# Four-corner summation of the gathered deformable-convolution samples on the vector engine, with its semaphore counts

A Trainium2 kernel in raw Bass, reviewed for correctness before it was run.

## The reference

~~~python
import numpy as np
import jax
import jax.numpy as jnp
def _softmax(x, axis=-1):
    return jax.nn.softmax(x, axis=axis)
def _gelu(x):
    return jax.nn.gelu(x, approximate=True)
def _silu(x):
    return jax.nn.silu(x)
def _sigmoid(x):
    return jax.nn.sigmoid(x)
def _layernorm(x, axis=-1, eps=1e-05):
    m = jnp.mean(x, axis=axis, keepdims=True)
    v = jnp.var(x, axis=axis, keepdims=True)
    return (x - m) / jnp.sqrt(v + eps)
def _scatter_add(tgt, idx, src, axis=0):
    return tgt.at[idx].add(src)
def _segment_sum(src, seg, n):
    return jax.ops.segment_sum(src, seg, n)
kernel_name = 'mk_conv_preact_d2_conv_nchw64_r2_24f79a'
def setup_inputs(seed: int=0):
    np.random.seed(seed)
    _w = jnp.asarray
    def _rec_inputs():
        import jax
        import jax.numpy as jnp
        _gk = jax.random.key(seed)
        x = -0.0002091 + 1 * jax.random.normal(jax.random.fold_in(_gk, 1), (32, 32, 56, 56), jnp.float32)
        return x
    x = _rec_inputs()
    def _L0_conv_setup():
        import jax, jax.numpy as jnp
        import numpy as np
        A_LEVELS = 15.0
        BN_EPS = 1e-05
        def quant_act_4bit(x):
            c = jnp.clip(x, 0.0, 1.0)
            q = jnp.round(c * A_LEVELS) / A_LEVELS
            return c + jax.lax.stop_gradient(q - c)
        def binarize_w(w):
            alpha = jnp.mean(jnp.abs(w))
            b = jnp.sign(w) * alpha
            return w + jax.lax.stop_gradient(b - w)
        key = jax.random.key(seed)
        k1, k2, k3, k4 = jax.random.split(key, 4)
        x = jax.random.normal(k1, (32, 32, 56, 56), dtype=jnp.float32)
        w = jax.random.normal(k2, (32, 32, 3, 3), dtype=jnp.float32) * 0.05
        gamma = jnp.ones((32,), dtype=jnp.float32)
        beta = jnp.zeros((32,), dtype=jnp.float32)
        bn_mean = jax.random.normal(k3, (32,), dtype=jnp.float32) * 0.1
        bn_var = jax.random.uniform(k4, (32,), dtype=jnp.float32) + 0.5
        return {'x': x, 'w': w, 'gamma': gamma, 'beta': beta, 'bn_mean': bn_mean, 'bn_var': bn_var}
    _L0_conv_all = _L0_conv_setup()
    _L0_conv_in = {k: v for k, v in _L0_conv_all.items() if k in ('w', 'gamma', 'beta', 'bn_mean', 'bn_var')}
    del _L0_conv_all
    def _L1_conv_setup():
        import jax, jax.numpy as jnp
        import numpy as np
        KS = 3
        def conv2d(x, w, pad, stride=1):
            return jax.lax.conv_general_dilated(x, w, (stride, stride), [(pad, pad), (pad, pad)], dimension_numbers=('NCHW', 'OIHW', 'NCHW'))
        def deform_conv(x, wp, bp, wc):
            b, c, h, w = x.shape
            N = KS * KS
            offset = conv2d(x, wp, 1) + bp[None, :, None, None]
            xpad = jnp.pad(x, ((0, 0), (0, 0), (1, 1), (1, 1)))
            Hp, Wp = (h + 2, w + 2)
            rng = jnp.arange(-(KS - 1) // 2, (KS - 1) // 2 + 1, dtype=x.dtype)
            pnx, pny = jnp.meshgrid(rng, rng, indexing='ij')
            p_n = jnp.concatenate([pnx.reshape(-1), pny.reshape(-1)])
            p0x = jnp.broadcast_to(jnp.arange(1, h + 1, dtype=x.dtype)[:, None], (h, w))
            p0y = jnp.broadcast_to(jnp.arange(1, w + 1, dtype=x.dtype)[None, :], (h, w))
            p0 = jnp.concatenate([jnp.broadcast_to(p0x, (N, h, w)), jnp.broadcast_to(p0y, (N, h, w))], 0)
            p = p0[None] + p_n[None, :, None, None] + offset
            p = jnp.transpose(p, (0, 2, 3, 1))
            qf = jax.lax.stop_gradient(jnp.floor(p))
            qltx = jnp.clip(qf[..., :N], 0, Hp - 1)
            qlty = jnp.clip(qf[..., N:], 0, Wp - 1)
            qrbx = jnp.clip(qf[..., :N] + 1, 0, Hp - 1)
            qrby = jnp.clip(qf[..., N:] + 1, 0, Wp - 1)
            px = jnp.clip(p[..., :N], 0, Hp - 1)
            py = jnp.clip(p[..., N:], 0, Wp - 1)
            g_lt = (1 + (qltx - px)) * (1 + (qlty - py))
            g_rb = (1 - (qrbx - px)) * (1 - (qrby - py))
            g_lb = (1 + (qltx - px)) * (1 - (qrby - py))
            g_rt = (1 - (qrbx - px)) * (1 + (qlty - py))
            xflat = xpad.reshape(b, c, Hp * Wp)
            def gather(qx, qy):
                idx = (qx.astype(jnp.int32) * Wp + qy.astype(jnp.int32)).reshape(b, 1, -1)
                idx = jnp.broadcast_to(idx, (b, c, idx.shape[-1]))
                return jnp.take_along_axis(xflat, idx, axis=2).reshape(b, c, h, w, N)
            xo = g_lt[:, None] * gather(qltx, qlty) + g_rb[:, None] * gather(qrbx, qrby) + g_lb[:, None] * gather(qltx, qrby) + g_rt[:, None] * gather(qrbx, qlty)
            xo = xo.reshape(b, c, h, w, KS, KS).transpose(0, 1, 2, 4, 3, 5).reshape(b, c, h * KS, w * KS)
            return conv2d(xo, wc, 1, stride=KS)
        key = jax.random.key(seed)
        B, C, H, W = (4, 32, 128, 128)
        DIM, S0 = (32, 5)
        ks = jax.random.split(key, 14)
        s = 0.02
        inp = {'x': jax.random.normal(ks[0], (B, C, H, W), jnp.float32), 'wp_a': jax.random.normal(ks[1], (2 * KS * KS, C, 3, 3), jnp.float32) * s, 'bp_a': jnp.zeros((2 * KS * KS,), jnp.float32), 'wc_a': jax.random.normal(ks[2], (C, C, KS, KS), jnp.float32) * s, 'w1_a': jax.random.normal(ks[3], (C, C, 1, 1), jnp.float32) * s, 'b1_a': jax.random.normal(ks[4], (C,), jnp.float32) * s, 'wp_p': jax.random.normal(ks[5], (2 * KS * KS, C, 3, 3), jnp.float32) * s, 'bp_p': jnp.zeros((2 * KS * KS,), jnp.float32), 'wc_p': jax.random.normal(ks[6], (C, C, KS, KS), jnp.float32) * s, 'w1_p': jax.random.normal(ks[7], (C, C, 1, 1), jnp.float32) * s, 'b1_p': jax.random.normal(ks[8], (C,), jnp.float32) * s, 'w0': jax.random.normal(ks[9], (DIM, C, S0, S0), jnp.float32) * s, 'b0': jax.random.normal(ks[10], (DIM,), jnp.float32) * s}
        return inp
    _L1_conv_all = _L1_conv_setup()
    _L1_conv_in = {k: v for k, v in _L1_conv_all.items() if k in ('wp_a', 'bp_a', 'wc_a', 'w1_a', 'b1_a', 'wp_p', 'bp_p', 'wc_p', 'w1_p', 'b1_p', 'w0', 'b0')}
    del _L1_conv_all
    return {'x': x, 'L0_conv_w': _L0_conv_in['w'], 'L0_conv_gamma': _L0_conv_in['gamma'], 'L0_conv_beta': _L0_conv_in['beta'], 'L0_conv_bn_mean': _L0_conv_in['bn_mean'], 'L0_conv_bn_var': _L0_conv_in['bn_var'], 'L1_conv_wp_a': _L1_conv_in['wp_a'], 'L1_conv_bp_a': _L1_conv_in['bp_a'], 'L1_conv_wc_a': _L1_conv_in['wc_a'], 'L1_conv_w1_a': _L1_conv_in['w1_a'], 'L1_conv_b1_a': _L1_conv_in['b1_a'], 'L1_conv_wp_p': _L1_conv_in['wp_p'], 'L1_conv_bp_p': _L1_conv_in['bp_p'], 'L1_conv_wc_p': _L1_conv_in['wc_p'], 'L1_conv_w1_p': _L1_conv_in['w1_p'], 'L1_conv_b1_p': _L1_conv_in['b1_p'], 'L1_conv_w0': _L1_conv_in['w0'], 'L1_conv_b0': _L1_conv_in['b0']}
def reference(x, L0_conv_w, L0_conv_gamma, L0_conv_beta, L0_conv_bn_mean, L0_conv_bn_var, L1_conv_wp_a, L1_conv_bp_a, L1_conv_wc_a, L1_conv_w1_a, L1_conv_b1_a, L1_conv_wp_p, L1_conv_bp_p, L1_conv_wc_p, L1_conv_w1_p, L1_conv_b1_p, L1_conv_w0, L1_conv_b0):
    import jax
    import jax.numpy as jnp
    def _L0_conv_ref(x, w, gamma, beta, bn_mean, bn_var):
        import jax, jax.numpy as jnp
        import numpy as np
        A_LEVELS = 15.0
        BN_EPS = 1e-05
        def quant_act_4bit(x):
            c = jnp.clip(x, 0.0, 1.0)
            q = jnp.round(c * A_LEVELS) / A_LEVELS
            return c + jax.lax.stop_gradient(q - c)
        def binarize_w(w):
            alpha = jnp.mean(jnp.abs(w))
            b = jnp.sign(w) * alpha
            return w + jax.lax.stop_gradient(b - w)
        aq = quant_act_4bit(x)
        wq = binarize_w(w)
        y = jax.lax.conv_general_dilated(aq, wq, window_strides=(1, 1), padding=((1, 1), (1, 1)), dimension_numbers=('NCHW', 'OIHW', 'NCHW'))
        inv = gamma / jnp.sqrt(bn_var + BN_EPS)
        y = y * inv[None, :, None, None] + (beta - bn_mean * inv)[None, :, None, None]
        return jax.nn.relu(y)
    def _L1_conv_ref(x, wp_a, bp_a, wc_a, w1_a, b1_a, wp_p, bp_p, wc_p, w1_p, b1_p, w0, b0):
        import jax, jax.numpy as jnp
        import numpy as np
        KS = 3
        def conv2d(x, w, pad, stride=1):
            return jax.lax.conv_general_dilated(x, w, (stride, stride), [(pad, pad), (pad, pad)], dimension_numbers=('NCHW', 'OIHW', 'NCHW'))
        def deform_conv(x, wp, bp, wc):
            b, c, h, w = x.shape
            N = KS * KS
            offset = conv2d(x, wp, 1) + bp[None, :, None, None]
            xpad = jnp.pad(x, ((0, 0), (0, 0), (1, 1), (1, 1)))
            Hp, Wp = (h + 2, w + 2)
            rng = jnp.arange(-(KS - 1) // 2, (KS - 1) // 2 + 1, dtype=x.dtype)
            pnx, pny = jnp.meshgrid(rng, rng, indexing='ij')
            p_n = jnp.concatenate([pnx.reshape(-1), pny.reshape(-1)])
            p0x = jnp.broadcast_to(jnp.arange(1, h + 1, dtype=x.dtype)[:, None], (h, w))
            p0y = jnp.broadcast_to(jnp.arange(1, w + 1, dtype=x.dtype)[None, :], (h, w))
            p0 = jnp.concatenate([jnp.broadcast_to(p0x, (N, h, w)), jnp.broadcast_to(p0y, (N, h, w))], 0)
            p = p0[None] + p_n[None, :, None, None] + offset
            p = jnp.transpose(p, (0, 2, 3, 1))
            qf = jax.lax.stop_gradient(jnp.floor(p))
            qltx = jnp.clip(qf[..., :N], 0, Hp - 1)
            qlty = jnp.clip(qf[..., N:], 0, Wp - 1)
            qrbx = jnp.clip(qf[..., :N] + 1, 0, Hp - 1)
            qrby = jnp.clip(qf[..., N:] + 1, 0, Wp - 1)
            px = jnp.clip(p[..., :N], 0, Hp - 1)
            py = jnp.clip(p[..., N:], 0, Wp - 1)
            g_lt = (1 + (qltx - px)) * (1 + (qlty - py))
            g_rb = (1 - (qrbx - px)) * (1 - (qrby - py))
            g_lb = (1 + (qltx - px)) * (1 - (qrby - py))
            g_rt = (1 - (qrbx - px)) * (1 + (qlty - py))
            xflat = xpad.reshape(b, c, Hp * Wp)
            def gather(qx, qy):
                idx = (qx.astype(jnp.int32) * Wp + qy.astype(jnp.int32)).reshape(b, 1, -1)
                idx = jnp.broadcast_to(idx, (b, c, idx.shape[-1]))
                return jnp.take_along_axis(xflat, idx, axis=2).reshape(b, c, h, w, N)
            xo = g_lt[:, None] * gather(qltx, qlty) + g_rb[:, None] * gather(qrbx, qrby) + g_lb[:, None] * gather(qltx, qrby) + g_rt[:, None] * gather(qrbx, qlty)
            xo = xo.reshape(b, c, h, w, KS, KS).transpose(0, 1, 2, 4, 3, 5).reshape(b, c, h * KS, w * KS)
            return conv2d(xo, wc, 1, stride=KS)
        H, W = (x.shape[2], x.shape[3])
        xf = jnp.fft.rfft2(x, axes=(2, 3))
        amp = jnp.abs(xf)
        pha = jnp.angle(xf)
        amp3 = deform_conv(amp, wp_a, bp_a, wc_a)
        amp1 = conv2d(amp, w1_a, 0) + b1_a[None, :, None, None]
        pha3 = deform_conv(pha, wp_p, bp_p, wc_p)
        pha1 = conv2d(pha, w1_p, 0) + b1_p[None, :, None, None]
        eps = 1e-08
        real_13 = amp1 * jnp.cos(pha3) + eps
        imag_31 = amp3 * jnp.sin(pha1) + eps
        real_31 = amp3 * jnp.cos(pha1) + eps
        imag_13 = amp1 * jnp.sin(pha3) + eps
        out_c = real_13 + real_31 + 1j * (imag_31 + imag_13) + eps
        xr = jnp.abs(jnp.fft.irfft2(out_c, s=(H, W), axes=(2, 3)))
        s0 = w0.shape[2]
        return conv2d(xr, w0, s0 // 2) + b0[None, :, None, None]
    def _gn(v, G=32, eps=1e-05):
        B_, C_, H_, W_ = v.shape
        g = v.reshape(B_, G, C_ // G, H_, W_)
        m = jnp.mean(g, axis=(2, 3, 4), keepdims=True)
        s = jnp.var(g, axis=(2, 3, 4), keepdims=True)
        return ((g - m) / jnp.sqrt(s + eps)).reshape(v.shape)
    def _ln_c(v, eps=1e-06):
        m = jnp.mean(v, axis=1, keepdims=True)
        s = jnp.var(v, axis=1, keepdims=True)
        return (v - m) / jnp.sqrt(s + eps)
    def _ln_t(v, eps=1e-05):
        m = jnp.mean(v, axis=-1, keepdims=True)
        s = jnp.var(v, axis=-1, keepdims=True)
        return (v - m) / jnp.sqrt(s + eps)
    def _to_tokens(v):
        B_, C_, H_, W_ = v.shape
        return v.reshape(B_, C_, H_ * W_).transpose(0, 2, 1)
    def _from_tokens(t, like):
        B_, C_, H_, W_ = like.shape
        return t.transpose(0, 2, 1).reshape(B_, C_, H_, W_)
    x = x + _L0_conv_ref(_gn(x), L0_conv_w, L0_conv_gamma, L0_conv_beta, L0_conv_bn_mean, L0_conv_bn_var)
    x = x + _L1_conv_ref(_gn(x), L1_conv_wp_a, L1_conv_bp_a, L1_conv_wc_a, L1_conv_w1_a, L1_conv_b1_a, L1_conv_wp_p, L1_conv_bp_p, L1_conv_wc_p, L1_conv_w1_p, L1_conv_b1_p, L1_conv_w0, L1_conv_b0)
    return x
_drawn_inputs = setup_inputs
def setup_inputs(seed=0):
    import zlib
    import numpy as np
    out = dict(_drawn_inputs(seed))
    spreads = {'L0_conv_gamma': (1.0, 0.2),
     'L0_conv_beta': (0.0, 0.1),
     'L1_conv_bp_a': (0.0, 0.8),
     'L1_conv_bp_p': (0.0, 0.8)}
    factors = {'L1_conv_b1_a': 200.0,
     'L1_conv_wp_p': 3.833,
     'L1_conv_wc_p': 3.268,
     'L1_conv_w1_p': 2.897,
     'L1_conv_b1_p': 34.634,
     'L1_conv_b0': 2.711}
    for name, (base, spread) in spreads.items():
        noise = np.random.default_rng([zlib.crc32(name.encode()), seed]).standard_normal(out[name].shape)
        drawn = base * np.exp(spread * noise) if base else spread * noise
        out[name] = jnp.asarray(drawn.astype(out[name].dtype))
    for name, factor in factors.items():
        out[name] = (out[name] * factor).astype(out[name].dtype)
    return out
~~~

## The kernel before

This version passed the check below.

Parts that the change does not touch are left out, as marked.

~~~python
import numpy as np
import concourse.bass as bass
from concourse import mybir
from contextlib import ExitStack
F32 = mybir.dt.float32
BF16 = mybir.dt.bfloat16
U32 = mybir.dt.uint32
ALU = mybir.AluOpType
ACT = mybir.ActivationFunctionType
AX = mybir.AxisListType
B, C, H, W = 32, 32, 56, 56
KW = W // 2 + 1
IMG = H * W
TAPS = 9
NB = 2
QB = 4
NQ = B // QB
PB = 2
PH = PB * H
ZP = 60
SPX = H * KW
SAMPLED, ORDER = 2, (0, 1, 3, 2)
SB, SBC = 1, 7
SC = SB * SBC
SN = SBC * H
SUNITS = NB * SB * TAPS
SR = 3
QPX = (QB - 1) * SPX + H * (KW - SC)
T = -(-QPX // 128)
NK = NB * T
SLOTS = 6
NU = NK // SLOTS
assert NK % SLOTS == 0
HALF = SLOTS // 2
OFF = 2 * TAPS
PT = OFF + C
PTP = 64
ROW = KW * C
TX, TY = H + 1, KW + 1
CELLS = TX * TY
CELL = 4 * C
CG = 4
NG = C // CG
RB = 7
RFILLS = H // RB
RPX = RB * W
CFILLS = RFILLS // 2
EPS_GN = 1e-5
EPS_SPEC = 1e-8
LEVELS = 15.0
MAGIC = float(2 ** 23)
PI = float(np.pi)
TWO_PI_HI = 6.28125
TWO_PI_LO = float(2 * np.pi - 6.28125)
PI_BELOW = 3.1415925
KWG = -(-KW // 4)
O_COLS = [0, 7, 14, 22, KW]
OFILLS = len(O_COLS) - 1
WCOLS = W + 1
W_CUTS = [round(i * WCOLS / 16) for i in range(17)]
FAR = -2.0 ** 100
OWN = {0: [("index1", 0)]}
BACK = {0: [("back0", 0)], 1: [("back0", 1)], 2: [("back0", 2)], 3: [("back0", 3), ("back1", 0)],
        4: [("back1", 1)], 5: [("back1", 2)], 6: [("back1", 3)]}
FRONT = {7: [("l0", 0), ("l0", 1)], 8: [("fft0", 0)], 9: [("fft0", 1)], 10: [("fft0", 2)], 11: [("fft0", 3)],
         12: [("fft1", 0)], 13: [("fft1", 1), ("fft1", 2)], 14: [("index0", 0)], 15: [("fft1", 3)]}
UNITS = (0, 2, 2, 0, 2, 2, 1, 1, 1, 1, 2, 1, 1, 0, 1, 1)
assert sum(UNITS) == SUNITS and sum(UNITS[:14]) >= SUNITS // 2
PROLOGUE = [("l0", 0), ("l0", 1), ("fft0", 0), ("fft0", 1), ("fft0", 2), ("fft0", 3),
            ("fft1", 0), ("fft1", 1), ("fft1", 2), ("index0", 0), ("start", 0), ("fft1", 3)]
EPILOGUE = [("back0", 0), ("back0", 1), ("back0", 2), ("back0", 3),
            ("back1", 0), ("back1", 1), ("back1", 2), ("back1", 3)]
FILLS = {("l0", 0): RFILLS, ("fft", 0): 8 + 4, ("fft", 2): KWG + 2 * OFILLS, ("fft", 3): KWG + 2 * OFILLS,
# ... lines 74 to 86 left out
PROLOGUE_FILLS = sum(fills(n, s) for n, s in PROLOGUE)
DVE_L0, DVE_FFT, DVE_IDX, DVE_BACK = 21, 13, 11, 10
ACT_BACK = 2
def build(nc, a):
    x_rows = a["x"].rearrange("b c h w -> (b c) (h w)")
    out_rows = a["out"].rearrange("b c h w -> (b c) (h w)")
    x1_d = nc.dram_tensor("x1_d", (B * C, IMG), F32, kind="Internal").ap()
    xg_d = nc.dram_tensor("xg_d", (B, C, H, W), F32, kind="Internal").ap()
    table_d = nc.dram_tensor("table_d", (2 * NB * QB * CELLS, CELL), F32, kind="Internal").ap()
    off_d = nc.dram_tensor("off_d", (NB, 128 * T, OFF), F32, kind="Internal").ap()
    point_d = nc.dram_tensor("point_d", (NB, B * H, ROW), F32, kind="Internal").ap()
    def_d = nc.dram_tensor("def_d", (NB, 128 * T * C), F32, kind="Internal").ap()
    samp_d = nc.dram_tensor("samp_d", (2, NB, H, SC * C), F32, kind="Internal").ap()
    table_v = table_d.rearrange("(s x y) k -> s x y k", s=2 * NB * QB, x=TX)
    ctx = ExitStack()
    with ctx:
        def sb(name, shape, dt=F32):
            return ctx.enter_context(nc.sbuf_tensor(name, shape, dt))
        def sem(name):
            return ctx.enter_context(nc.semaphore(name))
# ... lines 107 to 137 left out
        ones = sb("ones", [128, 128])
        gath = sb("gath", [128, SLOTS, TAPS * CELL])
        idx_slot = sb("idx_slot", [128, SLOTS, TAPS], U32)
        idx_all = sb("idx_all", [128, NK, TAPS], U32)
        wgt = sb("wgt", [128, NK, TAPS, 4])
        xo = sb("xo", [128, SLOTS, TAPS * C])
        xo_t = sb("xo_t", [3 * C, HALF, 3 * 128])
        deform = sb("deform", [128, NK, C])
        US = 18000
        u = sb("u", [128, US])
        def areas():
# ... lines 149 to 153 left out
            return take
        setup = gath[:, :, :].rearrange("p s n -> p (s n)")
        zeros = setup[:, 0:TY * CELL]
        n_w, n_p = TAPS * 128, 2 * PTP + PH + KW
# ... lines 158 to 191 left out
        ring = [ctx.enter_context(nc.psum_tensor(f"ring{i}", [128, 512], F32)) for i in range(2)]
        ps_xt = [ctx.enter_context(nc.psum_tensor(f"ps_xt{i}", [128, 512], F32)) for i in range(2)]
        ps_x, ps_y, ps_acc = (ctx.enter_context(nc.psum_tensor(n, [128, 512], F32))
                              for n in ("ps_x", "ps_y", "ps_acc"))
        ps_def = ctx.enter_context(nc.psum_tensor("ps_def", [128, 512], F32))
# ... lines 197 to 260 left out
        idx_ready = sem("idx_ready")
        weighted = sem("weighted")
        xo_ready = sem("xo_ready")
        xt_full = sem("xt_full")
        xt_ready = sem("xt_ready")
# ... lines 266 to 297 left out
        FX, FK = 0, 8
        FZ, FO, FT = 0, KWG, KWG + OFILLS
        BY, BA, BZ, BO = 0, NG // 2, NG, 0
# ... lines 301 to 328 left out
        def _(pool):
            pool.wait_ge(zeroed, NB * QB * 16)
            with pool.Fori(0, NQ) as q:
                with pool.Fori(0, NU) as g:
                    for s in range(SLOTS):
                        pool.wait_ge(idx_ready, q * NK + g * SLOTS + s + 1)
                        pool.sem_inc(turn[0], 1)
                        for n in range(TAPS):
                            pool.indirect_dma_start(
                                gath[:, s, n * CELL:(n + 1) * CELL], None, table_d[:, :],
                                bass.IndirectOffsetOnAxis(idx_slot[:, s, n:n + 1], 0)).then_inc(gathered[s], 16)
        @block.sync
# ... lines 341 to 476 left out
        def _(pe):
# ... lines 478 to 481 left out
            def mid(q, g):
# ... lines 483 to 491 left out
                for s in range(SLOTS):
                    k = (q * NU + g) * SLOTS + s
                    pe.wait_ge(xo_ready, k + 1)
                    wait(pe, xt_ready, k + 1 - 2)
                    for t in range(3):
                        ins = nc.tensor.transpose(ps_xt[s % 2][0:3 * C, t * 128:(t + 1) * 128],
                                                  xo[:, s, t * 3 * C:(t + 1) * 3 * C], ident[:, :])
                    ins.then_inc(xt_full, 1)
                    if s:
# ... lines 501 to 722 left out
                            act.sem_inc(ring_free[(FX + i) % 2], 1)
                        for i in range(4):
                            bank = full(act, b0, FK + i)
                            v = bank[0:PH, 0:16 * KW].rearrange("p (m r k c) -> p r m k c", m=4, r=2, k=KW)
                            for r, dst in ((0, s_re), (1, s_im)):
                                ins = cp(dst.rearrange("p (k c) -> p k c", k=KW)[:, :, i * 8:(i + 1) * 8]
                                         .rearrange("p k (m c) -> p m k c", m=4), v[:, r])
                            ins.then_inc(ring_free[(FK + i) % 2], 1)
                        act.wait_ge(ring_free[(FK + 3) % 2], b0 + (FK + 3) // 2 + 1)
                        nc.scalar.activation(s_ax, s_re, ACT.Abs)
                        nc.scalar.activation(s_ay, s_im, ACT.Abs)
                        nc.scalar.activation(s_ss, s_re, ACT.Square)
                        nc.scalar.activation(s_sq, s_im, ACT.Square).then_inc(polar_ready, 1)
                    elif step == 1:
                        act.wait_ge(ss_ready, m + 1)
                        nc.scalar.activation(s_rt, s_ss, ACT.Sqrt).then_inc(root_ready, 1)
                        act.wait_ge(ratio_ready, m + 1)
                        nc.scalar.activation(s_at, s_at, ACT.Arctan).then_inc(atan_ready, 1)
                    else:
                        br = step - 2
                        for i in range(KWG):
                            bank = full(act, b0, FZ + i)
                            n = min(4, KW - 4 * i)
                            cp(s_z[:, 4 * i:4 * i + n, :, 2:2 + H],
                               bank[:, 0:n * PH].rearrange("p (m b h) -> p m b h", m=n, b=PB)).then_inc(z_ready, 1)
                            act.wait_ge(z_ready, m * (NB * KWG) + br * KWG + i + 1)
                            act.sem_inc(ring_free[(FZ + i) % 2], 1)
                        if pr == SAMPLED // PB:
                            act.wait_ge(map_ready[1], m + 1)
                            cp(samp_x[0:H, br, :], s_map[br][0:H, :])
                        for i in range(OFILLS):
                            bank = full(act, b0, FO + i)
                            if pr == SAMPLED // PB and i < SB:
                                for c2, (w0, n) in enumerate(((0, 4), (4, SBC - 4))):
                                    part = slice(c2 * PTP, c2 * PTP + OFF)
                                    lo = i * SN + w0 * H
                                    ins = nc.scalar.activation(
                                        samp_p[0:OFF, br, lo:lo + n * H].rearrange("p (w h) -> p w h", w=n),
                                        bank[part, 0:n * PH].rearrange("p (w n) -> p w n", w=n)[:, :, 0:H],
                                        ACT.Identity, bias=b_off[part, br:br + 1])
                                if i == SB - 1:
                                    ins.then_inc(samp_in, 1)
                            last_half = (O_COLS[i + 1] - O_COLS[i] - 4) * PH
                            if last_half == 4 * PH:
                                ins = nc.scalar.activation(s_t[:, i, :], bank[:, 0:4 * PH], ACT.Identity,
                                                           bias=b_off[:, br:br + 1])
                            else:
                                nc.scalar.activation(s_t[0:PTP, i, :], bank[0:PTP, 0:4 * PH], ACT.Identity,
                                                     bias=b_off[0:PTP, br:br + 1])
                                ins = nc.scalar.activation(s_t[PTP:, i, 0:last_half], bank[PTP:, 0:last_half],
                                                           ACT.Identity, bias=b_off[PTP:, br:br + 1])
                            ins.then_inc(t_ready, 1)
                            act.wait_ge(t_ready, m * (NB * OFILLS) + br * OFILLS + i + 1)
                            act.sem_inc(ring_free[(FO + i) % 2], 1)
                        for i in range(OFILLS):
                            bank = full(act, b0, FT + i)
                            ps = bank[0:PH, :].rearrange("p (n g o) -> p g n o", n=4, g=2)
                            for c2 in range(2):
                                lo, hi = O_COLS[i] + 4 * c2, min(O_COLS[i] + 4 * c2 + 4, O_COLS[i + 1])
                                cp(s_off[br][:, lo:hi, :], ps[:, c2, 0:hi - lo, 0:OFF])
                                ins = cp(s_pt[br][:, lo:hi, :], ps[:, c2, 0:hi - lo, OFF:PT])
                            ins.then_inc(ring_free[(FT + i) % 2], 1)
                elif name == "samp":
                    def tents_x(s):
                        u_n = f * SUNITS + s
                        tents = tent_x[:, s % 2, :]
                        act.wait_ge(px_full, u_n + 1)
                        nc.scalar.activation(tents, ps_x[0:PH, 0:SN], ACT.Abs, bias=x_less[:, :]).then_inc(dx_made, 1)
                        act.wait_ge(dx_made, u_n + 1)
                        act.sem_inc(px_used, 1)
                        nc.scalar.activation(tents, tents, ACT.Relu, scale=-1.0, bias=ones[0:PH, 0:1])\
                            .then_inc(tx_ready, 1)
                    def tents_y(s, h):
                        n = f * (2 * SUNITS) + (2 * s + h)
                        slot = (2 * s + h) % SR
                        if h == 0:
                            act.wait_ge(py_full, f * SUNITS + s + 1)
                        wait(act, ty_used, n + (1 - SR))
                        for j in range(4):
                            ins = nc.scalar.activation(tent_y[:, slot, j, :], ps_y[:, 0:SN], ACT.Abs,
                                                       bias=y_less[:, 4 * h + j:4 * h + j + 1])
                        ins.then_inc(dy_made, 1)
                        act.wait_ge(dy_made, n + 1)
                        if h == 1:
                            act.sem_inc(py_used, 1)
                        half = tent_y[:, slot, :, :].rearrange("p j n -> p (j n)")
                        nc.scalar.activation(half, half, ACT.Relu, scale=-1.0, bias=ones[:, 0:1])\
                            .then_inc(ty_ready, 1)
                    for s in step:
                        if s == 0:
                            tents_x(s)
                            tents_y(s, 0)
                        if s + 1 < SUNITS:
                            tents_x(s + 1)
                        tents_y(s, 1)
                        if s + 1 < SUNITS:
                            tents_y(s + 1, 0)
                        if s % TAPS == TAPS - 1:
                            i = s // TAPS
                            n = f * (NB * SB) + i
                            act.wait_ge(ty_used, f * (2 * SUNITS) + (2 * s + 2))
                            cp(samp_t[:, :], ps_acc[:, 0:SN]).then_inc(acc_copied, 1)
                            act.wait_ge(fold_full, n + 1)
                            wait(act, samp_out[i % 2], f * (NB * SB // 2 * 16) + i // 2 * 16)
                            cp(samp_s[:, i % 2, :], ps_acc[0:H, 0:SBC * C]).then_inc(samp_ready, 1)
                elif name[:4] == "back":
                    pr = int(name[4])
                    m = f * 2 + pr
                    if step == 0:
                        act.wait_ge(angle_ready, m + 1)
                        link = chained(act, achain_back, ACT_BACK, m)
                        nc.scalar.activation(k_sn, k_ph, ACT.Sin)
                        link(nc.scalar.activation(k_cs, k_ph, ACT.Sin, scale=0.5))
                        link(nc.scalar.activation(k_cs, k_cs, ACT.Square))
                        link()
                        act.sem_inc(trig_ready, 1)
                    if step == 1:
                        for i in range(NG // 2):
                            bank = full(act, b0, BY + i)
                            cp(k_y[:, 2 * i:2 * i + 2, :],
                               bank[0:CG * KW, 0:4 * PH].rearrange("p (g n) -> p g n", g=2)).then_inc(y_ready, 1)
                            act.wait_ge(y_ready, m * (NG // 2) + i + 1)
                            act.sem_inc(ring_free[(BY + i) % 2], 1)
                        for i in range(NG // 2):
                            bank = full(act, b0, BA + i)
                            nc.scalar.activation(
                                k_a[:, 2:2 + W, 2 * CG * i:2 * CG * (i + 1)].rearrange("p w (g c) -> p g w c", g=2),
                                bank[0:PH, 0:2 * CG * W].rearrange("p (g w c) -> p g w c", g=2, w=W),
                                ACT.Abs).then_inc(a5_ready, 1)
                            act.wait_ge(a5_ready, m * (NG // 2) + i + 1)
                            act.sem_inc(ring_free[(BA + i) % 2], 1)
                        for i in range(16):
                            bank = full(act, b0, BZ + i)
                            w0, w1 = W_CUTS[i], W_CUTS[i + 1]
                            cp(k_z[:, :, 2:2 + H, w0:w1].rearrange("p b h w -> p w b h"),
                               bank[:, 0:(w1 - w0) * PH].rearrange("p (w b h) -> p w b h", w=w1 - w0, b=PB))\
                                .then_inc(z5_ready, 1)
                            act.wait_ge(z5_ready, m * 16 + i + 1)
                            act.sem_inc(ring_free[(BZ + i) % 2], 1)
                    if step == 2:
                        for r in range(CFILLS):
                            bank = full(act, b0, BO + r)
                            for hh in range(2):
                                part = slice(hh * PB * C, (hh + 1) * PB * C)
                                ins = nc.scalar.activation(k_o[:, (2 * r + hh) * RPX:(2 * r + hh + 1) * RPX],
                                                           bank[part, 0:RPX], ACT.Identity, bias=b5[part, :])
                            ins.then_inc(conv_ready, 1)
                            act.wait_ge(conv_ready, m * CFILLS + r + 1)
                            act.sem_inc(ring_free[(BO + r) % 2], 1)
            program(act, mid, stage)
        @block.vector
        def _(dve):
            v = nc.vector
            v.memset(zeros, 0.0).then_inc(zeros_ready, 1)
            v.memset(ones[:, :], 1.0)
            v.memset(samp_x[:, :, :], 0.0)
            v.memset(samp_p[:, :, :], 0.0)
            dve.wait_ge(setup_act, 1)
            v.tensor_reduce(small[:, 0:1], abs_w, AX.X, ALU.add)
            v.tensor_scalar(small[:, 2:3], bnp[:, 3:4], 1e-5, None, ALU.add).then_inc(setup_dve, 1)
            dve.wait_ge(setup_act, 2)
            n = [1]
            def step1(ins):
                n[0] += 1
                ins.then_inc(setup_dve, 1)
                dve.wait_ge(setup_dve, n[0])
            step1(v.reciprocal(small[:, 4:5], small[:, 3:4]))
            step1(v.tensor_scalar(small[:, 7:8], small[:, 4:5], small[:, 4:5], small[:, 2:3], ALU.mult, ALU.mult))
            step1(v.tensor_scalar(small[:, 7:8], small[:, 7:8], -0.5, 1.5, ALU.mult, ALU.add))
            step1(v.tensor_scalar(small[:, 4:5], small[:, 4:5], small[:, 7:8], bnp[:, 0:1], ALU.mult, ALU.mult))
            step1(v.tensor_scalar(small[:, 7:8], bnp[:, 2:3], small[:, 4:5], None, ALU.mult))
            step1(v.tensor_tensor(bn_bias[:, :], bnp[:, 1:2], small[:, 7:8], ALU.subtract))
            dve.wait_ge(setup_sum, 1)
            step1(v.tensor_scalar(bn_scale[:, :], ps_def[:, 0:1], small[:, 4:5],
                                  1.0 / (QB * C * C * TAPS) / LEVELS, ALU.mult, ALU.mult))
            def fill_slot(s, k):
                v.tensor_copy(idx_slot[:, s, :], idx_all[:, k, :]).then_inc(idx_ready, 1)
            def mid(q, g):
                for s in range(SLOTS):
                    k = (q * NU + g) * SLOTS + s
                    dve.wait_ge(gathered[s], (q * NU + g) * (16 * TAPS) + 16 * TAPS)
                    weights = wgt[:, g * SLOTS + s, :, :].rearrange("p n k -> p (n k)")
                    rows = gath[:, s, :].rearrange("p (n c) -> p n c", c=C)
                    v.tensor_tensor(rows, rows, weights.unsqueeze(2).broadcast_to([128, 4 * TAPS, C]), ALU.mult)\
                        .then_inc(weighted, 1)
                    dve.wait_ge(weighted, k + 1)
                    wait(dve, xt_full, k + 1 - SLOTS)
                    v.tensor_reduce(xo[:, s, :].rearrange("p (n c) -> p n c", c=C),
                                    gath[:, s, :].rearrange("p (n k c) -> p n c k", k=4, c=C), AX.X, ALU.add)\
                        .then_inc(xo_ready, 1)
                    if not (isinstance(q, int) and q == NQ - 1 and g == NU - 1):
                        dve.wait_ge(xo_ready, k + 1)
                        fill_slot(s, (g + 1) % NU * SLOTS + s)
            def start():
                for s in range(SLOTS):
                    fill_slot(s, s)
            mid.start = start
            def rstd(link, n_th, f):
                dve.sem_inc(turn[1], 1)
                link(v.bn_aggr(small[:, 10:12], stats[:, :, :].rearrange("p a b -> p (a b)")))
                link(v.tensor_scalar(small[:, 5:6], small[:, 11:12], EPS_GN, None, ALU.add))
                dve.sem_inc(var_ready, 1)
                dve.wait_ge(std_ready, f * 2 + n_th + 1)
                link(v.reciprocal(small[:, 8:9], small[:, 6:7]))
                link(v.tensor_scalar(small[:, 7:8], small[:, 8:9], small[:, 8:9], small[:, 5:6], ALU.mult, ALU.mult))
                link(v.tensor_scalar(small[:, 7:8], small[:, 7:8], -0.5, 1.5, ALU.mult, ALU.add))
                link(v.tensor_tensor(small[:, 8:9], small[:, 8:9], small[:, 7:8], ALU.mult))
            def stage(name, f, step, no, b0):
                if step == 0 and name[:5] != "index":
                    wait(dve, stage_open, no)
                if name == "l0":
                    if step == 0:
                        link = stage.link = chained(dve, chain_l0, DVE_L0, f)
                        v.memset(l_q[:, 0:1, :], 0.0)
                        v.memset(l_q[:, H + 1:H + 2, :], 0.0)
                        v.memset(l_q[:, 1:1 + H, 0:1], 0.0)
                        v.memset(l_q[:, 1:1 + H, W + 1:W + 2], 0.0)
                        dve.wait_ge(x_in, f * 16 + 16)
                        for i in range(7):
                            ins = v.bn_stats(stats[:, i, :], l_x[:, i * 448:(i + 1) * 448])
                        link(ins)
                        rstd(link, 0, f)
                        link(v.tensor_scalar(small[:, 8:9], small[:, 8:9], LEVELS, None, ALU.mult))
                        link(v.tensor_scalar(small[:, 9:10], small[:, 10:11], small[:, 8:9], -1.0, ALU.mult, ALU.mult))
                        link(v.tensor_scalar(l_t, l_x, small[:, 8:9], small[:, 9:10], ALU.mult, ALU.add))
                        link(v.tensor_scalar(l_t, l_t, 0.0, LEVELS, ALU.max, ALU.min))
                        link(v.tensor_scalar(l_q[:, 1:1 + H, 1:1 + W], l_t.rearrange("p (h w) -> p h w", h=H),
                                             MAGIC, -MAGIC, ALU.add, ALU.add))
                        dve.sem_inc(quant_ready, 1)
                        for r in range(RFILLS):
                            dve.wait_ge(bn_ready, f * RFILLS + r + 1)
                            part = l_x[:, r * RPX:(r + 1) * RPX]
                            v.tensor_tensor(part, part, l_s[:, r % 2, :], ALU.add).then_inc(x1_ready, 1)
                        dve.wait_ge(x1_ready, f * RFILLS + RFILLS)
                        return
                    link = stage.link
                    for i in range(7):
                        ins = v.bn_stats(stats[:, i, :], l_x[:, i * 448:(i + 1) * 448])
                    link(ins)
                    rstd(link, 1, f)
                    link(v.tensor_scalar(small[:, 9:10], small[:, 10:11], small[:, 8:9], -1.0, ALU.mult, ALU.mult))
                    link(v.tensor_scalar(l_t, l_x, small[:, 8:9], small[:, 9:10], ALU.mult, ALU.add))
                    link()
                    dve.sem_inc(xg_ready, 1)
                elif name[:3] == "fft":
                    pr = int(name[3])
                    m = f * 2 + pr
                    if step == 0:
                        stage.link = chained(dve, chain_fft, DVE_FFT, m)
                        for br in range(NB):
                            v.memset(s_map[br][:, 0:2 * C], 0.0)
                            v.memset(s_map[br][:, 31 * C:], 0.0)
                    elif step == 1:
                        link = stage.link
                        dve.wait_ge(polar_ready, m + 1)
                        v.tensor_tensor(s_ss, s_ss, s_sq, ALU.add).then_inc(ss_ready, 1)
                        link(v.scalar_tensor_tensor(s_mx, s_ax, 1e-30, s_ay, ALU.max, ALU.max))
                        v.tensor_tensor(s_tm, s_ax, s_ay, ALU.min)
                        link(v.reciprocal(s_mx, s_mx))
                        v.tensor_tensor(s_at, s_tm, s_mx, ALU.mult).then_inc(ratio_ready, 1)
                        v.tensor_tensor(s_sw, s_ay, s_ax, ALU.is_gt)
                        link(v.tensor_scalar(s_xn, s_re, 0.0, PI, ALU.is_lt, ALU.mult))
                        dve.wait_ge(root_ready, m + 1)
                        link(v.tensor_scalar(s_tm, s_rt, 1e-18, None, ALU.max))
                        link(v.reciprocal(s_tm, s_tm))
                        link(v.scalar_tensor_tensor(s_tm, s_ss, 0.5, s_tm, ALU.mult, ALU.mult))
                        v.scalar_tensor_tensor(s_map[0][:, 2 * C:(2 + KW) * C], s_rt, 0.5, s_tm, ALU.mult, ALU.add)\
                            .then_inc(map_ready[0], 1)
                        dve.wait_ge(atan_ready, m + 1)
                        link(v.scalar_tensor_tensor(s_at, s_sw, PI / 2, s_at, ALU.mult, ALU.subtract))
                        link(v.scalar_tensor_tensor(s_at, s_at, -1.0, s_at, ALU.mult, ALU.max))
                        link(v.tensor_tensor(s_at, s_at, s_xn, ALU.subtract))
                        link(v.scalar_tensor_tensor(s_at, s_at, -1.0, s_at, ALU.mult, ALU.max))
                        v.memset(s_z[:, :, :, 0:2], 0.0)
                        v.memset(s_z[:, :, :, 58:60], 0.0)
                        link(v.tensor_scalar(s_mx, s_im, 0.0, 0.5, ALU.is_ge, ALU.subtract))
                        link(v.tensor_scalar(s_mx, s_mx, 2.0, None, ALU.mult))
                        link(v.tensor_tensor(s_map[1][:, 2 * C:(2 + KW) * C], s_at, s_mx, ALU.mult))
                        link()
                        dve.sem_inc(map_ready[1], 1)
                elif name == "samp":
                    for s in step:
                        for g in range(8):
                            if g % 4 == 0:
                                dve.wait_ge(ty_ready, f * (2 * SUNITS) + (2 * s + g // 4 + 1))
                            bank = full(dve, b0 + (s - step[0]) * 4, g)
                            tents = tent_y[:, (2 * s + g // 4) % SR, g % 4, :]
                            v.tensor_tensor(tents, tents, bank[:, 0:SN], ALU.mult).then_inc(ring_free[g % 2], 1)
                elif name[:5] == "index":
                    br = int(name[5])
                    i = f * 2 + br
                    link = chained(dve, chain_idx[br], DVE_IDX - br, f)
                    if br == 0:
                        link(v.tensor_tensor(cell0[:, :], cell_sum[:, :], cell0[:, :], ALU.subtract))
                    dve.wait_ge(off_in, i * 16 + 16)
                    X, Y = slice(0, TAPS), slice(TAPS, OFF)
                    v.tensor_scalar(n_pos[:, :, X], n_pos[:, :, X], 0.0, float(TX), ALU.max, ALU.min)
                    link(v.tensor_scalar(n_pos[:, :, Y], n_pos[:, :, Y], 0.0, float(TY), ALU.max, ALU.min))
                    link(v.tensor_scalar(n_fl, n_pos, MAGIC, -MAGIC, ALU.add, ALU.add))
                    link(v.tensor_tensor(n_gt, n_fl, n_pos, ALU.is_gt))
                    link(v.tensor_tensor(n_fl, n_fl, n_gt, ALU.subtract))
                    v.tensor_scalar(n_fl[:, :, X], n_fl[:, :, X], float(TX - 1), None, ALU.min)
                    link(v.tensor_scalar(n_fl[:, :, Y], n_fl[:, :, Y], float(TY - 1), None, ALU.min))
                    link(v.tensor_tensor(n_w1, n_pos, n_fl, ALU.subtract))
                    link(v.tensor_scalar(n_w0, n_w1, -1.0, 1.0, ALU.mult, ALU.add))
                    for k in range(4):
                        wx, wy = (n_w0, n_w1)[k // 2], (n_w0, n_w1)[k % 2]
                        ins = v.tensor_tensor(wgt[:, br * T:(br + 1) * T, :, k], wx[:, :, X], wy[:, :, Y], ALU.mult)
                    link(v.scalar_tensor_tensor(n_id, n_fl[:, :, X], float(TY), n_fl[:, :, Y], ALU.mult, ALU.add))
                    link(v.tensor_tensor(n_id, n_id, cell0[:, :].unsqueeze(2).broadcast_to([128, T, TAPS]), ALU.add))
                    link(v.tensor_scalar(idx_all[:, br * T:(br + 1) * T, :], n_id, float(br * QB * CELLS), None,
                                         ALU.add))
                    link()
                    dve.sem_inc(index_done, 1)
                else:
                    pr = int(name[4])
                    m = f * 2 + pr
                    if step == 0:
                        link = chained(dve, chain_back, DVE_BACK, m)
                        v.memset(k_a[:, 0:2, :], 0.0)
                        v.memset(k_a[:, 2 + W:, :], 0.0)
                        dve.wait_ge(parts_in, f * (6 + 8) * 16 + (6 + 8 * pr) * 16)
                        link(v.tensor_scalar(k_k, k_ph, 1 / (2 * PI), 1.5 * MAGIC, ALU.mult, ALU.add))
                        link(v.tensor_scalar(k_k, k_k, 1.5 * MAGIC, None, ALU.subtract))
                        link(v.scalar_tensor_tensor(k_ph, k_k, -TWO_PI_HI, k_ph, ALU.mult, ALU.add))
                        link(v.scalar_tensor_tensor(k_ph, k_k, -TWO_PI_LO, k_ph, ALU.mult, ALU.add))
                        v.tensor_scalar(k_ph, k_ph, -PI_BELOW, PI_BELOW, ALU.max, ALU.min).then_inc(angle_ready, 1)
                        dve.wait_ge(trig_ready, m + 1)
                        link(v.tensor_scalar(k_cs, k_cs, -2.0, 1.0, ALU.mult, ALU.add))
                        link(v.tensor_tensor(k_cs, k_am, k_cs, ALU.mult))
                        link(v.tensor_tensor(k_sn, k_am, k_sn, ALU.mult))
                        v.tensor_scalar(k_cs[:, 0:ROW], k_cs[:, 0:ROW], 3 * EPS_SPEC, None, ALU.add)
                        link(v.tensor_scalar(k_sn[:, 0:ROW], k_sn[:, 0:ROW], 2 * EPS_SPEC, None, ALU.add))
                        for r, t in enumerate((k_cs, k_sn)):
                            p0, p1 = (t[:, i * ROW:(i + 1) * ROW].rearrange("p (w g c) -> p w g c", w=KW, g=NG)
                                      for i in range(2))
                            ins = v.tensor_tensor(k_ri[:, r].rearrange("p g (w c) -> p w g c", w=KW), p0, p1, ALU.add)
                        link(ins)
                        v.memset(k_z[:, :, 0:2, :], 0.0)
                        link(v.memset(k_z[:, :, 2 + H:, :], 0.0))
                        link()
                        dve.sem_inc(mix_ready, 1)
                    if step == 3:
                        dve.wait_ge(x1_in, m * 16 + 16)
                        dve.wait_ge(conv_ready, m * CFILLS + CFILLS)
                        v.tensor_tensor(k_x, k_x, k_o, ALU.add).then_inc(sum_ready, 1)
            program(dve, mid, stage)
def constants():
    def trig(n, m):
        k = np.outer(np.arange(n), np.arange(m)) % H
        c, s = np.cos(2 * np.pi * k / H), np.sin(2 * np.pi * k / H)
        c[(k == 14) | (k == 42)] = 0.0
        s[(k == 0) | (k == 28)] = 0.0
        return c, s
    out = {}
    c, s = trig(H, H)
    f1 = np.zeros((PB, H, PB, 2 * H))
    for b in range(PB):
        f1[b, :, b, :] = np.concatenate([c, -s], 1)
    out["f1"] = f1.reshape(PH, PB, 2 * H)
    cw, sw = trig(W, KW)
    f2 = np.zeros((2, W, 2, 2, KW, 2))
    for j in range(2):
        f2[j, :, 0, 0, :, j], f2[j, :, 0, 1, :, j] = cw, -sw
        f2[j, :, 1, 0, :, j], f2[j, :, 1, 1, :, j] = sw, cw
    out["f2"] = f2.reshape(2 * W, 2, 4 * KW)
    i1 = np.zeros((PB, H, 2, 2, PB, H))
    for b in range(PB):
        i1[b, :, 0, 0, b, :], i1[b, :, 0, 1, b, :] = c / H, s / H
        i1[b, :, 1, 0, b, :], i1[b, :, 1, 1, b, :] = -s / H, c / H
    out["i1"] = i1.reshape(PH, 2, 2 * PH)
    times = np.full((KW, 1), 2.0)
    times[0] = times[-1] = 1.0
    i2 = np.zeros((KW, CG, 2, W, CG))
    for j in range(CG):
# ... lines 1098 to 1105 left out
    out["fold"] = np.tile(np.eye(C), (4, 1))
# ... lines 1107 to 1112 left out
    rows, cols = np.tile(np.arange(H), PB), np.arange(KW)
# ... lines 1114 to 1120 left out
def layouts(inputs):
# ... lines 1122 to 1128 left out
    out["bnp"] = np.stack([np.tile(f["L0_conv_" + n], QB) for n in ("gamma", "beta", "bn_mean", "bn_var")], 1)
# ... lines 1130 to 1157 left out
    out["b5"] = np.tile(f["L1_conv_b0"], 2 * PB).reshape(2 * PB * C, 1)
    return {k: np.ascontiguousarray(v) for k, v in out.items()}
def kernel(**inputs):
# ... lines 1161 to 1164 left out
    aps = {n: nc.dram_tensor("in_" + n, v.shape, mybir.dt.from_np(v.dtype), kind="ExternalInput").ap()
           for n, v in arrays.items()}
    aps["out"] = nc.dram_tensor("out_0", (B, C, H, W), F32, kind="ExternalOutput").ap()
# ... lines 1168 to 1171 left out
~~~

## The change

The bilinear sample of each tap is the sum of four weighted corner rows. The earlier version formed it with one strided `tensor_reduce` over the corner axis. The new version sums pairwise: corners 2 and 3 are added in place onto corners 0 and 1, then the two halves that remain are added into `xo`. All three vector operations then read contiguous runs of channels, and `weighted` now counts two steps per sample tile.

~~~diff
--- before.py
+++ after.py
@@ -904,13 +904,16 @@
                     weights = wgt[:, g * SLOTS + s, :, :].rearrange("p n k -> p (n k)")
                     rows = gath[:, s, :].rearrange("p (n c) -> p n c", c=C)
                     v.tensor_tensor(rows, rows, weights.unsqueeze(2).broadcast_to([128, 4 * TAPS, C]), ALU.mult)\
                         .then_inc(weighted, 1)
-                    dve.wait_ge(weighted, k + 1)
+                    corner = gath[:, s, :].rearrange("p (n k c) -> p n (k c)", n=TAPS, c=C)
+                    low, high = corner[:, :, 0:2 * C], corner[:, :, 2 * C:]
+                    dve.wait_ge(weighted, 2 * k + 1)
+                    v.tensor_tensor(low, low, high, ALU.add).then_inc(weighted, 1)
+                    dve.wait_ge(weighted, 2 * k + 2)
                     wait(dve, xt_full, k + 1 - SLOTS)
-                    v.tensor_reduce(xo[:, s, :].rearrange("p (n c) -> p n c", c=C),
-                                    gath[:, s, :].rearrange("p (n k c) -> p n c k", k=4, c=C), AX.X, ALU.add)\
-                        .then_inc(xo_ready, 1)
+                    v.tensor_tensor(xo[:, s, :].rearrange("p (n c) -> p n c", c=C),
+                                    low[:, :, 0:C], low[:, :, C:], ALU.add).then_inc(xo_ready, 1)
                     if not (isinstance(q, int) and q == NQ - 1 and g == NU - 1):
                         dve.wait_ge(xo_ready, k + 1)
                         fill_slot(s, (g + 1) % NU * SLOTS + s)
             def start():
~~~

## The check

The check is the build for the chip, then a run in the instruction-level simulator with its race detector on. The run must end, and the outputs must be finite and agree with the reference within bounds. The ways it can end:

A. it passes
B. a data race: two accesses to the same memory (SBUF, PSUM or DRAM) that nothing orders, a PSUM bank conflict among them
C. a semaphore race: a wait that different increments can meet, or an increment or clear that is not ordered with a wait and can change what the wait sees
D. deadlock or hang: instructions wait on each other for ever, whether the build finds the cycle, the simulator stops, or the run times out
E. NaN or inf turns up in an output or on the way
F. wrong values: finite, but they differ from the reference by more than the check allows
G. a read of memory that was never written or still holds another tile's data, or an access out of bounds
H. the build refuses the kernel: no space, an operand or instruction that the hardware rules do not allow, or a check of the builder such as low-precision accumulation
I. the chip stops the program with an error

## The review, before the run

**Order inside one trip (most at risk).** The three vector operations form a read-after-write chain through `gath[:, s, :]`. The Trainium skill's VectorE page says that program order alone does not make such a chain safe, so each link needs a wait.
- The multiply increments `weighted`, and `dve.wait_ge(weighted, 2 * k + 1)` stands before the first add.
- The first add increments it again, and `dve.wait_ge(weighted, 2 * k + 2)` stands before the second add.

Both links are covered.

**Counts.** T = ceil(6104 / 128) = 48, so NK = 96, NU = 16 and NQ = 8. `k = (q * NU + g) * SLOTS + s` runs through 0..767 without gaps.
- Before trip k, `weighted` holds 2k. The multiply brings it to 2k+1 and the first add to 2k+2. For k = 0 the waits are 1 and 2; for k = 767 they are 1535 and 1536.
- Only one increment is outstanding at each wait, so no other increment can meet it.
- The maximum of 1536 is far below the 8·16·144 = 18432 that `gathered[s]` already reaches.
- In the visible code only the vector engine's `mid` waits on `weighted`. The tensor engine uses `xo_ready`, and Pool uses `idx_ready`. A hidden wait on the old scale of k+1 would be loosened, but none of the shown hand-offs needs one.

**Reuse of `gath`.** Pool's next gather into slot s waits for `idx_ready`, which `fill_slot` raises. `fill_slot` follows `dve.wait_ge(xo_ready, k + 1)`, and `xo_ready` is now incremented by the second add, the last reader of `gath`. The in-place add that reads `high` and writes `low` finished earlier, behind the 2k+2 wait. The final group issues no further gather. Each slot has its own `gath[:, s, :]`, so an incoming gather into another slot touches other bytes.

**Reuse of `xo`.** `wait(dve, xt_full, k + 1 - SLOTS)` still stands before the only write to `xo[:, s, :]`. The first add writes only `gath`, so it may run before that wait. `xo_ready` still rises once per k, so `pe.wait_ge(xo_ready, k + 1)` keeps its meaning.

**Layout.** Each tap owns CELL = 4·32 = 128 contiguous floats, in corner-then-channel order.
- `corner` is [128, 9, 128]; `low` is columns 0..63 (corners 0, 1) and `high` is columns 64..127 (corners 2, 3).
- After the first add, columns 0..31 hold k0+k2 and columns 32..63 hold k1+k3.
- `low[:, :, C:]` ends at `low`'s own bound of 64, so it is 32 wide and does not pick up `high`.
- The output view is [128, 9, 32], equal to both inputs.
- The (k c) merge has strides 32 and 1 with c = 32, so it collapses to one unit-step dimension.

**In-place operand.** `low` is both first input and output, through the identical pattern. `high` is disjoint from it. The multiply already uses `rows, rows`. `tensor_tensor` has no two-port mode that would reorder its halves.

**Operand rules.** Every operand is fp32 SBUF starting at partition 0, so no two inputs start in different quadrants. Two free dimensions fit the instruction. PSUM is not touched. Per the skill's SBUF page, two SBUF inputs on the vector engine contend with GpSimd instructions that read SBUF. That contention is a delay, not an ordering fault.

**Uninitialised reads.** The wait on `gathered[s]` covers all nine gathers, 144 per trip. The multiply then covers all 36·32 columns. Both adds read only bytes written there.

**Numerics.** Four fp32 terms are summed as (k0+k2)+(k1+k3) instead of in sequence. The difference is a last-bit rounding. It comes after the floor and index decisions and after the phase branch cuts, so nothing amplifies it into a jump.

**Least trusted place.** `2 * k + 1` has the integer on the left of what is, inside the q loop, a runtime expression. The visible code always writes the runtime value first, as in `f * 2 + br`. If reflected multiplication were missing, the build would stop. It is an affine expression of the usual kind (192·q plus a constant) and should lower like the others.

Chances: A 92%, B 2%, C 1%, D 1%, E 0.5%, F 1%, G 0.5%, H 2%, I 0%.

Forecast: A

## The result

The version passed the check. It also gave the right result on a Trainium2 chip.

## Why

The change turns a two-step chain on the vector engine into a three-step chain over the same bytes, and it doubles the scale of one semaphore. It holds because every new dependence got its own wait and the signals to other engines stayed on the last instruction.

**The chain through `gath`.** The multiply writes all 36 rows of 32 floats in slot s, the first add rewrites the lower half of each tap, and the second add reads that half. `dve.wait_ge(weighted, 2 * k + 1)` stands before the first add and `dve.wait_ge(weighted, 2 * k + 2)` before the second. From the constants, T = 48, NK = 96 and NU = 16, so k runs from 0 to 767. `weighted` is 2k at the start of a trip, 2k+1 after the multiply and 2k+2 after the first add, ending at 1536.

The likely slip is to keep the old threshold `k + 1` on the first wait. At k = 0 it would still work. At k = 1 the threshold would be 2, which trip 0 has already reached, so the add could start before the multiply had landed. Leaving out the second wait would leave the second add unordered with the write of `low`. Neither variant was run.

**Release of `gath` to the gathers.** Pool refills slot s only after `idx_ready`, which `fill_slot` raises after `dve.wait_ge(xo_ready, k + 1)`. `xo_ready` now sits on the second add, the last reader of the slot. Had the release followed the first add instead, the next indirect DMA could have overwritten `low` while the second add read it (not run). The new data is awaited through `gathered[s]`, 144 per trip.

**Release of `xo`.** `wait(dve, xt_full, k + 1 - SLOTS)` still precedes the only instruction in `mid` that writes `xo[:, s, :]`. `xo_ready` still rises once per trip, so the tensor engine's `pe.wait_ge(xo_ready, k + 1)` needed no edit.

**Layout.** A tap holds 128 contiguous floats, corner first and channel second. `low` is corners 0 and 1, `high` is corners 2 and 3. After the first add, `low[:, :, 0:C]` holds corners 0+2 and `low[:, :, C:]` holds 1+3. The second slice stops at `low`'s own end, 64, so all three operands are [128, 9, 32]. Slicing `corner[:, :, C:]` there would have given a width of 96, which does not match the output.

**In-place write.** `low` is input and output through one identical pattern and `high` is disjoint from it. The preceding multiply already worked in place on `rows`.

**Numerics.** The four products are now added as two pairs. Only the fp32 rounding of the sum can change, and it comes after the cell indices and weights have been fixed.

The run passed in the simulator with its race detector and gave the right result on the chip, so the build accepted `2 * k + 1` and the new views. The evidence does not show the speed gained, the size of the rounding difference, or which waits the chip would have forgiven.

## On a chip

A simulator pass alone leaves open how closely consecutive vector instructions overlap on silicon: the Trainium skill's page "VectorE: DVE Perf Modes" reports stale reads between two such instructions with no semaphore between them. Here the two `weighted` waits in the code cover that case, and the chip result was right. Whether the two-input adds delay gathers issued from Pool, and by how much, was not measured in anything shown.

## The review in hindsight

The forecast was right. The deciding step was the count: "Before trip k, `weighted` holds 2k. The multiply brings it to 2k+1 and the first add to 2k+2." With only one increment outstanding at each wait, it closes both the data-race and the semaphore-race suspicion for the chain inside one trip. The second decisive step was noticing that `xo_ready` had moved to the second add, the last reader of `gath`, before `fill_slot` lets the next gather in.

The place named as least trusted, the integer on the left in `2 * k + 1`, was a question about the builder that the visible code could not answer. The passing build settles it.

The review also says that a hidden wait on `weighted` at the old scale would be loosened. That was the honest limit of reading with lines left out, and the pass gives no sign of such a wait.

## What to carry to other kernels

When splitting an instruction adds an increment to a counting semaphore, recompute every threshold as increments per trip times the number of finished trips, plus the increments of the current trip up to and including the awaited one, and test it at the first two trips, where a stale scale can already let a wait through early. Check that each signal to another engine covers the new last reader or writer of the buffer: here `xo_ready` sits on it, and `idx_ready` is raised after a wait for it. For a pairwise sum in place, write out which columns hold which partial sum after each step, and give each dependent step its own wait even on one engine.
